# A change to a kernel

A Trainium2 kernel in raw Bass. Each change is traced through the code before it is run; then its result is given, and at the end why.

## The inputs

The reference program's inputs, by name, type and shape:

~~~text
L0_attn_hidden_states: float32 [4, 1024, 128]
L0_attn_w_q: float32 [1024, 128]
L0_attn_w_k: float32 [256, 128]
L0_attn_w_v: float32 [256, 128]
L0_attn_w_o: float32 [128, 1024]
L0_attn_w_kgen: float32 [3, 128]
L0_attn_b_kgen: float32 [3]
L0_attn_w_conv: float32 [128, 1, 3]
L0_attn_b_conv: float32 [128]
L0_ffn_Wr: float32 [128, 8]
L0_ffn_br: float32 [8]
L0_ffn_W1: float32 [8, 128, 512]
L0_ffn_b1: float32 [8, 512]
L0_ffn_W2: float32 [8, 512, 128]
L0_ffn_b2: float32 [8, 128]
L1_attn_Wqkv: float32 [1536, 128]
L1_attn_Wo: float32 [128, 512]
L1_ffn_router_w: float32 [128, 16]
L1_ffn_router_b: float32 [16]
L1_ffn_w1: float32 [16, 128, 256]
L1_ffn_b1: float32 [16, 256]
L1_ffn_w2: float32 [16, 256, 128]
L1_ffn_b2: float32 [16, 128]
~~~

## The kernel

This version passes the check below. Parts that the changes do not touch are left out, as marked.

~~~python
from contextlib import ExitStack
import numpy as np
import concourse.bass as bass
from concourse import mybir
F32, BF16, F16, U32 = (mybir.dt.float32, mybir.dt.bfloat16, mybir.dt.float16, mybir.dt.uint32)
ALU = mybir.AluOpType
ACT = mybir.ActivationFunctionType
AX = mybir.AxisListType.X
P = 128
BANK = 512
START = 1
EPS = 1e-5
def gated_layers(nc, x_in, w_q, w_k, w_v, w_o, w_kgen, b_kgen, w_conv, b_conv,
                 wr0, br0, w1_0, b1_0, w2_0, b2_0, w_qkv, w_o1, wr1, br1, w1_1, b1_1, w2_1, b2_1,
                 pos_t, out):
    B, S, C = x_in.shape
    D = 64
    NH = w_q.shape[0] // D
    NKV = w_k.shape[0] // D
    REP = NH // NKV
    T = S // P
    NT = B * T
    HALF = T // 2
    NCH = S // D
# ... lines 25 to 28 left out
    NH1 = w_o1.shape[1] // D
    SCALE = float(D) ** -0.5
# ... lines 31 to 39 left out
    with ctx:
# ... lines 41 to 44 left out
        ps = ctx.enter_context(nc.psum_tensor("ps", [P, 8, BANK], F32))
        x_sb = sb("x_sb", [P, NT, C])
        xnt = sb("xnt", [P, B, S + 2])
        big1 = sb("big1", [P, 2, 8, BANK])
        big2 = sb("big2", [P, T, NH * D])
        wt = sb("wt", [P, WCOLS])
        hcur = sb("hcur", [P, S])
        g_cur = sb("g_cur", [P, T, C])
        kst = sb("kst", [P, NKV, S], F16)
        kst2 = sb("kst2", [P, NKV, S], F16)
        vbd = sb("vbd", [P, NKV, T, OC])
        qhi = [sb(f"qhi{i}", [P, S], F16) for i in range(2)]
        q2 = [sb(f"q2{i}", [P, S], F16) for i in range(2)]
        wq_dup = [sb(f"wq_dup{i}", [P, P]) for i in range(2)]
        wk_dup = sb("wk_dup", [P, NKV, P])
        weighted_sb = [sb(f"weighted{i}", [P, NCH, D]) for i in range(2)]
# ... lines 61 to 94 left out
        pos2 = vcur[:].rearrange("p t c -> p (t c)")[:, 0:S]
# ... lines 96 to 124 left out
        s_psum, s_max, mhi_ready, m_ready, mt_psum, mt_ready = named(
            "s_psum", "s_max", "mhi_ready", "m_ready", "mt_psum", "mt_ready")
        st_psum, e_ready, pv_psum, inv_ready, sumw_ready, coef_ready, weighted_a, weighted_b, weighted = named(
            "st_psum", "e_ready", "pv_psum", "inv_ready", "sumw_ready", "coef_ready", "weighted_a",
            "weighted_b", "weighted")
        tree_step, chunks_summed, total_ready = named("tree_step", "chunks_summed", "total_ready")
        tinv_ready, att_normed, at_psum, at_ready, y_psum, prod_ready, x_ready = named(
            "tinv_ready", "att_normed", "at_psum", "at_ready", "y_psum", "prod_ready", "x_ready")
# ... lines 133 to 136 left out
        up_psum, up_ready, down_psum, acc_ready, gate1_ready, pos_loaded, ones_ready, masks_ready = named(
            "up_psum", "up_ready", "down_psum", "acc_ready", "gate1_ready", "pos_loaded", "ones_ready",
            "masks_ready")
        h1_ready, v1_psum, v1_ready, w1_ready, qk_psum, qkf_ready, qk_hi, qk_ready = named(
            "h1_ready", "v1_psum", "v1_ready", "w1_ready", "qk_psum", "qkf_ready", "qk_hi", "qk_ready")
        s1_psum, s1_max, mhi1_ready, m1_ready, mt1_psum, mt1_ready, pv1_psum, inv1_ready, att1_ready = named(
            "s1_psum", "s1_max", "mhi1_ready", "m1_ready", "mt1_psum", "mt1_ready", "pv1_psum", "inv1_ready",
            "att1_ready")
        at1_psum, at1_ready, y1_psum, prod1_ready, x1_ready = named(
            "at1_psum", "at1_ready", "y1_psum", "prod1_ready", "x1_ready")
        flat1 = big1[:].rearrange("p a b c -> p (a b c)")
        flat2 = big2[:].rearrange("p a b -> p (a b)")
        up_w = flat1[:, 0:E1 * F1].rearrange("p (e f) -> p e f", e=E1)
        down_w = flat1[:, E1 * F1:2 * E1 * F1].rearrange("p (e f c) -> p e f c", e=E1, f=F1 // P)
        gate1 = flat2[:, 0:NT * C].rearrange("p (t c) -> p t c", c=C)
        att1 = flat2[:, NT * C:NT * C + T * NH1 * D].rearrange("p (t f) -> p t f", t=T)
# ... lines 153 to 161 stand in the diff
        wraw = big2[:].rearrange("p a b -> p (a b)")[:, 0:WCOLS]
        hmid = big2[:].rearrange("p a b -> p (a b)")[:, 0:F0 // P * S].rearrange("p (f t) -> p f t", f=F0 // P)
        MROWS = slice(D, D + 32)
        mt_ps = ps[:, 7, :].bitcast(F16)[:, 0:P]
        o_ps = ps[:, 4:7, 0:3 * OC].rearrange("p a (b c) -> p a b c", c=D + 1)
        s_ps = ps[:, 0:2, :].rearrange("p a b -> p (a b)")
        W1B = S // BANK
        def wide(ap, n):
            shape = list(ap.shape) + [n]
            return ap.unsqueeze(len(ap.shape)).to_broadcast(shape)
# ... lines 172 to 185 left out
        def each_head1(eng, b, do):
            with eng.Fori(0, NH1 // 2 - 1) as g:
                for p in range(2):
                    do(b * NH1 + g * 2 + p, g * 2 + p, p, 3)
            for p in range(2):
                do(b * NH1 + NH1 - 2 + p, NH1 - 2 + p, p, 1 - p)
# ... lines 192 to 197 left out
        def _(sp):
# ... lines 199 to 231 left out
            sp.dma_start(pos2[0:D, :], pos_t).then_inc(pos_loaded, 16)
            sp.dma_start(pos2[D:P, :], pos_t).then_inc(pos_loaded, 16)
            sp.wait_ge(xt_psum, 2 * B * W1B)
# ... lines 235 to 243 left out
        def _(pool):
# ... lines 245 to 255 left out
            nc.gpsimd.memset(kst2[:], 0.0)
            nc.gpsimd.memset(q2[0][:], 0.0)
            nc.gpsimd.memset(q2[1][:], 0.0).then_inc(zeros_ready, 1)
# ... lines 259 to 266 left out
            pool.nop().then_inc(chunks_summed, 2)
            pool.wait_ge(w_copied, WCOLS // BANK)
            for kv in range(NKV):
                wk = wt[:, col["k"] + kv * D:col["k"] + (kv + 1) * D]
                nc.gpsimd.tensor_copy(wk_dup[:, kv, 0:D], wk)
                last = nc.gpsimd.tensor_copy(wk_dup[:, kv, D:P], wk)
            last.then_inc(wk_ready, 1)
            def stage_wq(H, g, j, p):
                pool.nop(nofuse=True)
                src = wt[:, bass.ds(col["q"] + g * REP * D + j * D, D)]
                nc.gpsimd.tensor_copy(wq_dup[p][:, 0:D], src)
                nc.gpsimd.tensor_copy(wq_dup[p][:, D:P], src).then_inc(wq_ready, 1)
            with pool.Fori(0, B) as b:
# ... lines 280 to 282 left out
                def head(H, g, j, left):
                    if left >= 2:
                        pool.wait_ge(q_psum, START + H + 1)
                        stage_wq(H + 2, g, j + 2, j % 2)
                    for t in range(T):
                        n = H * T + t
                        w = weighted_sb[t % 2]
                        pool.wait_ge(weighted, START + n + 1)
                        nc.gpsimd.tensor_tensor(w[:, 0:8, :], w[:, 0:8, :], w[:, 8:16, :], ALU.add).then_inc(tree_step, 1)
                        pool.wait_ge(tree_step, n * 3 + 1)
                        nc.gpsimd.tensor_tensor(w[:, 0:4, :], w[:, 0:4, :], w[:, 4:8, :], ALU.add).then_inc(tree_step, 1)
                        pool.wait_ge(tree_step, n * 3 + 2)
                        nc.gpsimd.tensor_tensor(w[:, 0:2, :], w[:, 0:2, :], w[:, 2:4, :], ALU.add).then_inc(tree_step, 1)
                        pool.wait_ge(tree_step, n * 3 + 3)
                        nc.gpsimd.tensor_tensor(big2[:, t, bass.ds(g * REP * D + j * D, D)], w[:, 0, :], w[:, 1, :],
                                                ALU.add).then_inc(chunks_summed, 1)
                each_head(pool, b, head)
            pool.wait_ge(x_ready, B * T)
            chain(pool_step, nc.gpsimd.memset(kst2[MROWS, 0:2, :], 1.0), pool, step)
            nc.gpsimd.memset(v1[:, :, :, D:D + 1], 1.0).then_inc(ones_ready, 1)
            with pool.Fori(0, B) as b:
                def stage_qk(H, h, p):
                    pool.nop(nofuse=True)
                    for i, dst in enumerate((wq_dup[p][:], wk_dup[:, p, :])):
                        src = wt[:, bass.ds(col["qkv"] + h * 3 * D + i * D, D)]
# ... lines 308 to 319 stand in the diff
        def _(act):
            for started in (g_ready, mt_ready, mt1_ready):
                act.nop().then_inc(started, START)
            def norm_act(L):
                for b in range(B):
                    act.wait_ge(centered, L * B + b + 1)
                    nc.scalar.activation(sq[:, b * T:(b + 1) * T, :], xn[:, b * T:(b + 1) * T, :],
                                         ACT.Square).then_inc(squared, 1)
                for b in range(B):
                    act.wait_ge(var_ready, L * B + b + 1)
                    nc.scalar.activation(stat[:, 3, b * T:(b + 1) * T], stat[:, 2, b * T:(b + 1) * T],
                                         ACT.Sqrt).then_inc(std_ready, 1)
                for u in range(B * W1B):
                    act.wait_ge(xt_psum, L * B * W1B + u + 1)
                    nc.scalar.copy(xnt[:, u // W1B, bass.ds(1 + u % W1B * BANK, BANK)], ps[:, u % 2, :]).then_inc(xt_copied, 1)
            norm_act(0)
            for u in range(WCOLS // BANK):
                act.wait_ge(w_psum, u + 1)
                nc.scalar.copy(wt[:, u * BANK:(u + 1) * BANK], ps[:, 2 + u % 2, :]).then_inc(w_copied, 1)
# ... lines 339 to 342 left out
            with act.Fori(0, B) as b:
                def q_leading(H, p):
                    act.wait_ge(q_psum, START + H + 1)
                    nc.scalar.mul(qhi[p][:], s_ps, SCALE).then_inc(q_hi, 1)
                def max_rows(H, p, half):
                    act.wait_ge(mt_psum, START + H * 2 + half + 1)
                    for t in range(HALF):
                        c0 = half * BANK + t * P
                        last = nc.scalar.copy(q2[p][MROWS, c0:c0 + P], mt_ps[32 * t:32 * t + 32, :])
# ... lines 352 to 361 left out
                for u in range(F0 // P * W1B):
                    f, half = u // W1B, u % W1B
                    act.wait_ge(f1_psum, b * 8 + u + 1)
                    nc.scalar.activation(hmid[:, f, half * BANK:(half + 1) * BANK], ps[:, u % 2, :], ACT.Relu,
                                         bias=b1e[:, f:f + 1]).then_inc(f1_ready, 1)
                act.wait_ge(prod_ready, START + b * T)
# ... lines 368 to 370 left out
                for kv in range(NKV):
                    act.wait_ge(k_psum, b * NKV + kv + 1)
                    k_ps = ps[:, 2 * (kv % 2):2 * (kv % 2) + 2, :].rearrange("p a b -> p (a b)")
                    nc.scalar.copy(kst[:, kv, :], k_ps)
                    nc.scalar.copy(kst2[0:D, kv, :], k_ps[0:D]).then_inc(k_hi, 1)
                for t in range(T):
                    act.wait_ge(v_psum, b * T + t + 1)
                    v_ps = ps[:, 4 + t % 2, 0:NKV * D].rearrange("p (k d) -> p k d", d=D)
                    nc.scalar.copy(vbd[0:D, :, t, 0:D], v_ps[0:D])
                    nc.scalar.copy(vbd[D:P, :, t, D + 1:OC - 1], v_ps[D:P]).then_inc(v_ready, 1)
                def take_values(g):
                    for t in (0, HALF):
                        nc.scalar.copy(vcur[:, t:t + HALF, :], vbd[:, g, t:t + HALF, :]).then_inc(vcur_ready, 1)
# ... lines 384 to 389 left out
                def head(H, g, j, left):
                    p = j % 2
                    max_rows(H, p, 1)
                    for t in range(T):
                        if t < HALF:
                            exps(H, 1, (2 * t, 2 * t + 1), H * T)
                        elif left >= 1:
# ... lines 397 to 399 left out
                        if t == HALF and left >= 2:
                            q_leading(H + 2, j % 2)
                    if j == REP - 1 and left >= 1:
# ... lines 403 to 405 left out
                for t in range(T):
# ... lines 407 to 410 left out
                    nc.scalar.copy(att_t[t % 2][:].rearrange("p a b -> p (a b)"), a_ps).then_inc(at_ready, 1)
# ... lines 412 to 414 left out
            for u in range(NT // 4):
                act.wait_ge(ct_psum, u + 1)
                nc.scalar.copy(att_t[u % 2][0:E1, 0:4, :].rearrange("p a b -> p (a b)"), ps[0:E1, u % 2, :]).then_inc(ct_ready, 1)
                act.wait_ge(b2_psum, u + 1)
                nc.scalar.copy(gate1[:, 4 * u:4 * u + 4, :].rearrange("p a b -> p (a b)"), ps[:, 2 + u % 2, :]).then_inc(b2_ready, 1)
            with act.Fori(0, NT // 4) as k:
                for e in range(E1):
                    for f in range(F1 // P):
                        u = k * E1 * 2 + e * 2 + f
                        act.wait_ge(up_psum, u + 1)
                        nc.scalar.activation(mid1[:, e % 4, f, :], ps[:, 2 * (e % 2) + f, :], ACT.Gelu,
                                             bias=b1_sb[:, f, e:e + 1]).then_inc(up_ready, 1)
            act.wait_ge(acc_ready, START + NT // 4 * E1 * 4)
            nc.scalar.activation(gate1, gate1, ACT.Silu).then_inc(gate1_ready, 1)
            with act.Fori(0, B) as b:
# ... lines 430 to 443 stand in the diff
                        c0 = half * BANK + t * P
                        last = nc.scalar.copy(q2[p][MROWS, c0:c0 + P], mt_ps[32 * t:32 * t + 32, :])
                    last.then_inc(mt1_ready, 1)
                def exps1(H, units, tiles_done=None):
                    for half, blk in units:
                        u = H * NU + unit_index(half, blk)
                        act.wait_ge(st_psum1, u + 1)
                        if tiles_done is not None:
                            act.wait_ge(pv1_psum, START + tiles_done)
# ... lines 453 to 460 stand in the diff
                    max_rows1(H, p, 1)
                    for t in range(T):
                        if t < HALF:
                            exps1(H, UNITS[1][2 * t:2 * t + 2], H * T)
                        elif left >= 1:
# ... lines 466 to 473 stand in the diff
                    if t >= 2:
                        act.wait_ge(y1_psum, b * T + t - 1)
                    nc.scalar.copy(att_t[t % 2][:, 0:4, :].rearrange("p a b -> p (a b)"), ps[:, t % 2, :]).then_inc(at1_ready, 1)
# ... lines 477 to 484 stand in the diff
            do(nc.vector.tensor_copy(ident_h[:], ident[:]))
            do(nc.vector.tensor_reduce(row_chunk[:], ident[:].rearrange("p (s c) -> p c s", c=16), AX, ALU.add))
            nc.vector.tensor_copy(ident_f16[:], ident[:])
            dve.wait_ge(zeros_ready, 1)
            for kv in range(NKV):
                last = nc.vector.tensor_copy(kst2[MROWS, kv, :].rearrange("p (c k) -> p c k", k=D),
                                             wide(row_chunk[MROWS, :], D))
            last.then_inc(spread_ready, 1)
            do(nc.vector.memset(ps[:, 6, 2 * OC:3 * OC], 0.0))
            do(nc.vector.memset(o_ps[:, 2, 4:6, D:D + 1], 1.0))
            def norm_dve(L):
                bs = lambda b: slice(b * T, (b + 1) * T)
                for b in range(B):
                    if L == 0:
                        dve.wait_ge(x_loaded[b], 16)
                    do(nc.vector.tensor_reduce(stat[:, 0, bs(b)], x_sb[:, bs(b), :], AX, ALU.add))
                    do(nc.vector.tensor_scalar(stat[:, 1, bs(b)], stat[:, 0, bs(b)], 1.0 / C, None, ALU.mult))
                    nc.vector.tensor_tensor(xn[:, bs(b), :], x_sb[:, bs(b), :], wide(stat[:, 1, bs(b)], C),
                                            ALU.subtract).then_inc(centered, 1)
                for b in range(B):
                    dve.wait_ge(squared, L * B + b + 1)
                    do(nc.vector.tensor_reduce(stat[:, 0, bs(b)], sq[:, bs(b), :], AX, ALU.add))
                    nc.vector.tensor_scalar(stat[:, 2, bs(b)], stat[:, 0, bs(b)], 1.0 / C, EPS, ALU.mult,
                                            ALU.add).then_inc(var_ready, 1)
                for b in range(B):
# ... lines 510 to 512 left out
                    nc.vector.tensor_tensor(xn[:, bs(b), :], xn[:, bs(b), :], wide(stat[:, 0, bs(b)], C),
                                            ALU.mult).then_inc(normed, 1)
            norm_dve(0)
            for b in range(B):
                dve.wait_ge(xt_copied, W1B * (b + 1))
                do(nc.vector.tensor_reduce(stat[:, 1, b:b + 1], xnt[:, b, 1:S + 1], AX, ALU.add))
            nc.vector.tensor_scalar(ctx_mean[:], stat[:, 1, 0:B], 1.0 / S, None, ALU.mult).then_inc(ctx_ready, 1)
            dve.wait_ge(route_psum, 1)
            for b in range(B):
                do(nc.vector.tensor_tensor(route[:, b, :], ps[0:1, 5, b * E0:(b + 1) * E0], br0_sb[:], ALU.add))
# ... lines 523 to 529 left out
            for b in range(B):
                do(nc.vector.tensor_scalar(conv_wg[:, b, 0:3], conv_w[:], gate[:, b:b + 1], None, ALU.mult))
                do(nc.vector.tensor_tensor(conv_wg[:, b, 3:4], conv_b[:], gate[:, b:b + 1], ALU.mult))
            with dve.Fori(0, B) as b:
                wg = lambda k: conv_wg[:, b, k:k + 1]
                nc.vector.tensor_scalar(hcur[:], xnt[:, b, 1:S + 1], wg(1), wg(3), ALU.mult, ALU.add).then_inc(conv_step, 1)
                dve.wait_ge(conv_step, b * 2 + 1)
                nc.vector.scalar_tensor_tensor(out=hcur[:], in0=xnt[:, b, 0:S], scalar=wg(0), in1=hcur[:],
                                               op0=ALU.mult, op1=ALU.add).then_inc(conv_step, 1)
                dve.wait_ge(conv_step, b * 2 + 2)
                nc.vector.scalar_tensor_tensor(out=hcur[:], in0=xnt[:, b, 2:S + 2], scalar=wg(2), in1=hcur[:],
                                               op0=ALU.mult, op1=ALU.add).then_inc(conv_ready, 1)
                for kv in range(NKV):
                    dve.wait_ge(k_hi, b * NKV + kv + 1)
                    k_ps = ps[:, 2 * (kv % 2):2 * (kv % 2) + 2, :].rearrange("p a b -> p (a b)")
                    nc.vector.tensor_tensor(kst[D:P, kv, :], k_ps[D:P], kst[D:P, kv, :], ALU.subtract).then_inc(k_ready, 1)
                def q_rest(H, p):
                    dve.wait_ge(q_hi, H + 1)
                    nc.vector.scalar_tensor_tensor(out=q2[p][0:D, :], in0=s_ps[0:D], scalar=SCALE, in1=qhi[p][0:D, :],
                                                   op0=ALU.mult, op1=ALU.subtract).then_inc(q_ready, 1)
                def maxima(H, t):
                    dve.wait_ge(s_psum, H * T + t + 1)
                    if t % HALF == 0:
                        dve.wait_ge(m_ready, START + H * 2 + t // HALF)
                    nc.vector.tensor_reduce(negm[:, t % HALF, :], s_ps.rearrange("p (c k) -> p c k", k=D), AX,
                                            ALU.max, negate=True).then_inc(s_max, 1)
                    if t % HALF == HALF - 1:
# ... lines 557 to 562 left out
                        nc.vector.tensor_tensor(mhl[:, :, 16:32], negm[:], mhl[:, :, 0:16], ALU.subtract).then_inc(m_ready, 1)
# ... lines 564 to 567 left out
                def head(H, g, j, left):
                    for t in range(T):
                        n = H * T + t
                        w, sw = weighted_sb[t % 2], sumw[j % 2]
# ... lines 572 to 575 left out
                        nc.vector.tensor_tensor(places(sw[:, t, :]), z, places(zinv[:]), ALU.mult).then_inc(sumw_ready, 1)
                        dve.wait_ge(sumw_ready, n + 1)
                        nc.vector.tensor_tensor(coef[:], sw[:, t, :], zinv[:], ALU.mult).then_inc(coef_ready, 1)
                        dve.wait_ge(coef_ready, n + 1)
                        dve.wait_ge(chunks_summed, n + 1)
                        nc.vector.tensor_tensor(w[:, 12:16, :], o_ps[:, 2, 0:4, 0:D], wide(coef[:, 12:16], D),
                                                ALU.mult).then_inc(weighted_a, 1)
                        nc.vector.tensor_tensor(w[:, 0:6, :], o_ps[:, 0, :, 0:D], wide(coef[:, 0:6], D),
                                                ALU.mult).then_inc(weighted_b, 1)
                        nc.vector.tensor_tensor(w[:, 6:12, :], o_ps[:, 1, :, 0:D], wide(coef[:, 6:12], D),
                                                ALU.mult).then_inc(weighted, 1)
                        if left >= 1:
                            maxima(H + 1, t)
                        if t == HALF and left >= 2:
                            q_rest(H + 2, j % 2)
                    nc.vector.tensor_reduce(total[:, bass.ds(g * REP + j, 1), :].rearrange("p a t -> p (a t)"),
                                            sw[:, :, 0:NCH], AX, ALU.add).then_inc(total_ready, 1)
                each_head(dve, b, head)
                dve.wait_ge(total_ready, (b + 1) * NH)
                nc.vector.tensor_scalar(tinv[:], total[:], 1e-9, None, ALU.add).then_inc(tinv_ready, 1)
# ... lines 596 to 599 left out
                for t in range(T):
                    heads = big2[:, t, :].rearrange("p (h d) -> p h d", d=D)
                    nc.vector.tensor_tensor(heads, heads, wide(tinv[:, :, t], D), ALU.mult).then_inc(att_normed, 1)
                dve.wait_ge(g_ready, START + ((b + 1) * T))
                for t in range(T):
                    dve.wait_ge(y_psum, b * T + t + 1)
                    nc.vector.tensor_tensor(prod[t % 2][:], ps[:, 4 + t % 2, 0:C], g_cur[:, t, :], ALU.mult).then_inc(prod_ready, 1)
                    dve.wait_ge(prod_ready, START + b * T + t + 1)
                    xt = x_sb[:, bass.ds(b * T + t, 1), :].rearrange("p a c -> p (a c)")
                    nc.vector.tensor_tensor(xt, xt, prod[t % 2][:], ALU.add).then_inc(x_ready, 1)
# ... lines 610 to 617 left out
            do(nc.vector.tensor_tensor(rt[0], logits, rb, ALU.add))
            do(nc.vector.tensor_reduce(row, rt[0], AX, ALU.max))
            nc.vector.tensor_tensor(rt[0], rt[0], wide(row, E1), ALU.subtract).then_inc(shifted, 1)
            dve.wait_ge(r_exp, 1)
            do(nc.vector.tensor_reduce(stat[:, 1, :], rt[1], AX, ALU.add))
            do(nc.vector.reciprocal(stat[:, 2, :], stat[:, 1, :]))
            do(nc.vector.tensor_tensor(rt[2], rt[1], wide(stat[:, 2, :], E1), ALU.mult))
# ... lines 625 to 631 left out
            do(nc.vector.tensor_reduce(stat[:, 3, :], rt[3], AX, ALU.add))
            one_dim = lambda ap: ap.rearrange("p t e -> p (t e)")
            do(nc.vector.tensor_tensor_scan(one_dim(rt[5]), one_dim(carry[:]), one_dim(rt[4]), 0.0, ALU.mult, ALU.add))
            do(nc.vector.tensor_tensor(rt[5], rt[5], wide(stat[:, 3, :], E1), ALU.add))
            do(nc.vector.tensor_scalar(rt[6], rt[5], 4.0, None, ALU.is_le))
            do(nc.vector.tensor_tensor(rt[4], rt[4], rt[6], ALU.mult))
            do(nc.vector.tensor_tensor(rt[3], rt[3], rt[4], ALU.add))
            do(nc.vector.tensor_tensor(rt[2], rt[2], rt[3], ALU.mult))
            do(nc.vector.tensor_reduce(stat[:, 1, :], rt[2], AX, ALU.add))
            do(nc.vector.reciprocal(stat[:, 2, :], stat[:, 1, :]))
            nc.vector.tensor_tensor(share[:], rt[2], wide(stat[:, 2, :], E1), ALU.mult).then_inc(share_ready, 1)
            dve.wait_ge(share_ready, 1)
            dve.wait_ge(b2_ready, NT // 4)
            with dve.Fori(0, NT // 4) as k:
                for e in range(E1):
                    dve.wait_ge(down_psum, k * E1 + e + 1)
                    for t in range(4):
                        n = k * E1 * 4 + e * 4 + t
                        whole = gate1[:, bass.ds(k * 4 + t, 1), :].rearrange("p a c -> p (a c)")
                        src = whole if e == 0 else acc[:, t, :]
                        dst = whole if e == E1 - 1 else acc[:, t, :]
                        if e > 0:
                            dve.wait_ge(acc_ready, START + n - 3)
                        nc.vector.scalar_tensor_tensor(
                            out=dst, in0=ps[:, 4 + e % 2, t * C:(t + 1) * C],
                            scalar=share[:, bass.ds(k * 4 + t, 1), e:e + 1].rearrange("p a c -> p (a c)"), in1=src,
# ... lines 658 to 677 stand in the diff
                        dve.wait_ge(m1_ready, START + H * 2 + t // HALF)
                    nc.vector.tensor_reduce(negm1[:, t % HALF, :], s_ps[:, 0:(t + 1) * P], AX, ALU.max,
                                            negate=True).then_inc(s1_max, 1)
                    if t % HALF == HALF - 1:
                        n = H * 2 + t // HALF
                        dve.wait_ge(s1_max, H * T + t + 1)
                        dve.wait_ge(mt1_psum, START + n)
                        nc.vector.tensor_scalar(mhl[:, :, 0:1], negm1[:], F16_MAX, -F16_MAX, ALU.min,
                                                ALU.max).then_inc(mhi1_ready, 1)
# ... lines 687 to 696 stand in the diff
                        dve.wait_ge(pv1_psum, START + n + 1)
                        nc.vector.reciprocal(zinv1[:, t:t + 1], ps[:, 4 + t % 2, D:D + 1]).then_inc(inv1_ready, 1)
                        if left >= 1:
                            maxima1(H + 1, t)
# ... lines 701 to 708 stand in the diff
                    dve.wait_ge(y1_psum, b * T + t + 1)
                    gt = gate1[:, bass.ds(b * T + t, 1), :].rearrange("p a c -> p (a c)")
                    nc.vector.tensor_tensor(prod[t % 2][:], ps[:, 4 + t % 2, 0:C], gt, ALU.mult).then_inc(prod1_ready, 1)
                    dve.wait_ge(prod1_ready, b * T + t + 1)
                    xt = x_sb[:, bass.ds(b * T + t, 1), :].rearrange("p a c -> p (a c)")
                    nc.vector.tensor_tensor(xt, xt, prod[t % 2][:], ALU.add).then_inc(x1_ready, 1)
        @block.tensor
        def _(pe):
            for started in (q_psum, pv_psum, mt_psum, qk_psum, mt1_psum, pv1_psum):
                pe.nop().then_inc(started, START)
            def norm_pe(L):
                for u in range(B * W1B):
                    pe.wait_ge(normed, L * B + u // W1B + 1)
                    if u >= 2:
                        pe.wait_ge(xt_copied, L * B * W1B + u - 1)
# ... lines 724 to 729 left out
            for u in range(WCOLS // BANK):
# ... lines 731 to 748 left out
            pe.wait_ge(xt_copied, B * W1B)
            pe.wait_ge(w_copied, WCOLS // BANK)
            pe.wait_ge(conv_ready, 1)
            pe.wait_ge(zeros_ready, 1)
            with pe.Fori(0, B) as b:
                pe.wait_ge(expert_loaded, b * 64 + 64)
                for u in range(F0 // P * W1B):
                    f, half = u // W1B, u % W1B
                    if u >= 2:
                        pe.wait_ge(f1_ready, b * 8 + u - 1)
                    nc.tensor.matmul(ps[:, u % 2, :], w1e[:, f * P:(f + 1) * P],
                                     xnt[:, b, bass.ds(1 + half * BANK, BANK)], start=True, stop=True).then_inc(f1_psum, 1)
# ... lines 761 to 771 left out
                for kv in range(NKV):
# ... lines 773 to 776 left out
                    for i in range(W1B):
                        last = nc.tensor.matmul(ps[:, 2 * (kv % 2) + i, :], wk_dup[:, kv, :],
                                                hcur[:, i * BANK:(i + 1) * BANK], start=True, stop=True)
                    last.then_inc(k_psum, 1)
                for t in range(T):
                    if t >= 2:
                        pe.wait_ge(v_ready, b * T + t - 1)
                    nc.tensor.matmul(ps[:, 4 + t % 2, 0:NKV * D], hcur[:, t * P:(t + 1) * P],
                                     wt[:, col["v"]:col["v"] + NKV * D], start=True, stop=True).then_inc(v_psum, 1)
                def queries(H, p):
                    pe.wait_ge(wq_ready, H + 1)
                    for i in range(W1B):
                        last = nc.tensor.matmul(ps[:, i, :], wq_dup[p][:], hcur[:, i * BANK:(i + 1) * BANK],
                                                start=True, stop=True)
                    last.then_inc(q_psum, 1)
                def scores(H, g, p, t, wait):
                    if wait:
                        pe.wait_ge(s_max, H * T + t)
                    for i in range(W1B):
                        last = nc.tensor.matmul(ps[:, i, :], qhi[p][:, t * P:(t + 1) * P],
                                                kst[:, g, i * BANK:(i + 1) * BANK], start=True, stop=True)
                    last.then_inc(s_psum, 1)
                def turn_maxima(H, half):
                    pe.wait_ge(m_ready, START + H * 2 + half + 1)
                    pe.wait_ge(mt_ready, START + H * 2 + half)
                    nc.tensor.transpose(mt_ps, mhl[:].rearrange("p a b -> p (a b)"), ident_f16[:]).then_inc(mt_psum, 1)
                def turned_scores(H, g, p, half, units, first=False):
                    for blk in units:
# ... lines 805 to 807 left out
                        if not (first and blk < 2):
                            pe.wait_ge(e_ready, u - 1)
                        dst = ps[:, 2 + blk % 2, :]
                        kb = kst[:, g, blk * P:(blk + 1) * P]
                        nc.tensor.matmul(dst, kb, qhi[p][:, half * BANK:(half + 1) * BANK], start=True, stop=False)
                        nc.tensor.matmul(dst, kst2[:, g, blk * P:(blk + 1) * P], q2[p][:, half * BANK:(half + 1) * BANK],
# ... lines 814 to 824 left out
                turned_scores(b * NH, 0, 0, 0, range(8), first=True)
                def head(H, g, j, left):
                    p = j % 2
                    g_next, p_next = (g, 1 - p) if j < REP - 1 else (g + 1, 1 - p)
                    for t in range(T):
                        n = H * T + t
                        for blk in range(T):
                            if blk == 0:
                                pe.wait_ge(weighted_a, START + n)
                            if blk == 2:
                                pe.wait_ge(weighted_b, START + n)
                            if blk == 5:
                                pe.wait_ge(weighted, START + n)
# ... lines 838 to 848 left out
                        if t == HALF and left >= 1:
                            turn_maxima(H + 1, 0)
                        if left >= 1:
                            if t == HALF + 1 and left >= 2:
                                pe.wait_ge(q_ready, H + 3)
                            scores(H + 1, g_next, p_next, t, True)
                        if t < HALF:
                            turned_scores(H, g, p, 1, (2 * t, 2 * t + 1))
                        elif left >= 1:
                            turned_scores(H + 1, g_next, p_next, 0, (2 * t - 8, 2 * t - 7))
                        if t == HALF and left >= 2:
# ... lines 860 to 866 stand in the diff
                    for f in range(8):
# ... lines 868 to 873 stand in the diff
                    for f in range(8):
                        last = nc.tensor.matmul(ps[:, 4 + t % 2, 0:C], att_t[t % 2][:, f, :],
                                                wt[:, col["o"] + f * P:col["o"] + (f + 1) * P],
                                                start=(f == 0), stop=(f == 7))
                    last.then_inc(y_psum, 1)
            norm_pe(1)
            pe.wait_ge(xt_copied, 2 * B * W1B)
            pe.wait_ge(pos_loaded, 16 * 7)
            tile = lambda n: xnt[:, n // T, 1 + n % T * P:1 + (n % T + 1) * P]
            for n in range(NT):
# ... lines 884 to 901 left out
            with pe.Fori(0, B) as b, pe.Fori(0, W1B) as half:
                k = b * W1B + half
                chunk = xnt[:, b, bass.ds(1 + half * BANK, BANK)]
# ... lines 905 to 911 left out
                def down(e):
                    n = k * E1 + e
                    pe.wait_ge(up_ready, n * 2 + 2)
                    if e >= 2:
                        pe.wait_ge(acc_ready, START + n * 4 - 4)
# ... lines 917 to 922 left out
                pe.wait_ge(acc_ready, START + k * E1 * 4)
# ... lines 924 to 927 left out
                    down(e)
            pe.wait_ge(ones_ready, 1)
            pe.wait_ge(acc_ready, START + NT // 4 * E1 * 4)
            with pe.Fori(0, B) as b:
                pe.wait_ge(h1_ready, b + 1)
                for t in range(T):
                    if t >= 2:
                        pe.wait_ge(v1_ready, b * T + t - 1)
                    wv = wt[:, col["qkv"]:col["qkv"] + NH1 * 3 * D].rearrange("p (h d) -> p h d", h=NH1)
# ... lines 937 to 948 stand in the diff
                    last_bank = t * P // BANK
                    for c in range(last_bank + 1):
                        n = min(BANK, (t + 1) * P - c * BANK)
                        last = nc.tensor.matmul(ps[:, c, 0:n], qhi[p][:, t * P:(t + 1) * P],
                                                kst[:, p, c * BANK:c * BANK + n], start=True, stop=(c < last_bank))
                    d = t * P % BANK
                    nc.tensor.matmul(ps[:, last_bank, d:d + P], ident_h[:], mask_qk[:], start=False,
                                     stop=True).then_inc(s1_psum, 1)
                def turn_maxima1(H, half):
                    pe.wait_ge(m1_ready, START + H * 2 + half + 1)
                    pe.wait_ge(mt1_ready, START + H * 2 + half)
                    nc.tensor.transpose(mt_ps, mhl[:].rearrange("p a b -> p (a b)"), ident_f16[:]).then_inc(mt1_psum, 1)
                def turned_scores1(H, p, units, first=False):
                    for half, blk in units:
                        u = H * NU + unit_index(half, blk)
                        c0 = unit_cols(half, blk)
                        if blk == 0 or (half, blk) == units[0]:
                            pe.wait_ge(mt1_ready, START + H * 2 + half + 1)
                        if not (first and blk < 2):
                            pe.wait_ge(e_ready1, u - 1)
                        dst = ps[:, 2 + blk % 2, c0:BANK]
                        kb = kst[:, p, blk * P:(blk + 1) * P]
                        q0 = half * BANK + c0
                        nc.tensor.matmul(dst, kb, qhi[p][:, q0:(half + 1) * BANK], start=True, stop=False)
                        last = nc.tensor.matmul(dst, kst2[:, p, blk * P:(blk + 1) * P], q2[p][:, q0:(half + 1) * BANK],
                                                start=False, stop=(blk < half * HALF))
                        if blk >= half * HALF:
                            last = nc.tensor.matmul(ps[:, 2 + blk % 2, c0:c0 + P], ident_h[:], mask_kq[:],
# ... lines 977 to 995 stand in the diff
                        half = t // HALF
                        pe.wait_ge(att1_ready, START + (n - 1 if t > 0 else n))
                        for blk in range(t + 1):
                            if t % HALF == 0:
                                pe.wait_ge(e_ready1, H * NU + unit_index(half, blk) + 1)
                            if t % HALF != 0 and blk == t:
                                pe.wait_ge(e_ready1, H * NU + unit_index(half, blk) + 1)
                            last = nc.tensor.matmul(ps[:, 4 + t % 2, 0:D + 1],
                                                    big1[:, half, blk, bass.ds(t % HALF * P, P)],
                                                    v1[:, bass.ds(h, 1), blk, :].rearrange("p a c -> p (a c)"),
                                                    start=(blk == 0), stop=(blk == t))
                        last.then_inc(pv1_psum, 1)
                        if t == 0:
                            turn_maxima1(H, 1)
# ... lines 1010 to 1028 stand in the diff
                        pe.wait_ge(at1_ready, b * T + t - 1)
# ... lines 1030 to 1035 stand in the diff
                    for f in range(4):
                        last = nc.tensor.matmul(ps[:, 4 + t % 2, 0:C], att_t[t % 2][:, f, :],
                                                wt[:, col["o1"] + f * P:col["o1"] + (f + 1) * P],
                                                start=(f == 0), stop=(f == 3))
                    last.then_inc(y1_psum, 1)
_INS = ['L0_attn_hidden_states', 'L0_attn_w_q', 'L0_attn_w_k', 'L0_attn_w_v', 'L0_attn_w_o', 'L0_attn_w_kgen',
        'L0_attn_b_kgen', 'L0_attn_w_conv', 'L0_attn_b_conv', 'L0_ffn_Wr', 'L0_ffn_br', 'L0_ffn_W1', 'L0_ffn_b1',
        'L0_ffn_W2', 'L0_ffn_b2', 'L1_attn_Wqkv', 'L1_attn_Wo', 'L1_ffn_router_w', 'L1_ffn_router_b', 'L1_ffn_w1',
        'L1_ffn_b1', 'L1_ffn_w2', 'L1_ffn_b2']
def position_table(seq, dim):
# ... lines 1046 to 1063 left out
~~~

## The check

Each version is built for the chip and then run in the instruction-level simulator with its race detector on. The run must end, and the outputs must be finite and agree with the reference within bounds. A version can fail by a data race, a semaphore race, a deadlock, NaN or inf, wrong values, a read of memory that it has not written, or a refusal by the build. The simulator fills memory that was never written with NaN and refuses most reads of bytes that still belong to an earlier tile.

## Change 1, to the kernel above

~~~diff
--- before.py
+++ after.py
@@ -153,9 +153,11 @@
         mid1 = flat2[:, NT * C:NT * C + 4 * 2 * BANK].rearrange("p (a f t) -> p a f t", a=4, f=F1 // P)
         rt = [flat2[:, NT * C + i * BANK:NT * C + (i + 1) * BANK].rearrange("p (t e) -> p t e", e=E1)
               for i in range(7)]
-        qkf = weighted_sb[0][:].rearrange("p a b -> p (a b)")
+        qkf = [w[:].rearrange("p a b -> p (a b)") for w in weighted_sb]
         v1 = vbd[:].rearrange("p k t c -> p (k t c)").rearrange("p (h t c) -> p h t c", h=NH1, t=T)
         NU = HALF + T
+        PARTS = [(0, 0), (1, 0), (0, 1), (1, 1)]
+        NP = len(PARTS)
         UNITS = [[(0, blk) for blk in range(HALF)], [(1, blk) for blk in range(T)]]
         xn = big1[:].rearrange("p a b c -> p (a b c)")[:, 0:NT * C].rearrange("p (t c) -> p t c", c=C)
         sq = big1[:].rearrange("p a b c -> p (a b c)")[:, NT * C:2 * NT * C].rearrange("p (t c) -> p t c", c=C)
@@ -308,12 +310,12 @@
                         nc.gpsimd.tensor_copy(dst[:, 0:D], src)
                         last = nc.gpsimd.tensor_copy(dst[:, D:P], src)
                     last.then_inc(w1_ready, 1)
-                pool.wait_ge(qk_psum, START + b * NH1 * 2)
+                pool.wait_ge(qk_psum, START + b * NH1 * NP)
                 stage_qk(b * NH1, 0, 0)
                 stage_qk(b * NH1 + 1, 1, 1)
                 def head1(H, h, p, left):
                     if left >= 2:
-                        pool.wait_ge(qk_psum, START + H * 2 + 2)
+                        pool.wait_ge(qk_psum, START + (H + 1) * NP)
                         stage_qk(H + 2, h + 2, p)
                 each_head1(pool, b, head1)
         @block.scalar
@@ -430,14 +432,15 @@
                 for t in range(T):
                     act.wait_ge(v1_psum, b * T + t + 1)
                     nc.scalar.copy(v1[:, :, t, 0:D], ps[:, 4 + t % 2, :].rearrange("p (h d) -> p h d", d=D)).then_inc(v1_ready, 1)
-                def leading(H, p):
-                    for i in range(2):
-                        act.wait_ge(qkf_ready, H * 2 + i + 1)
-                        if i == 0:
-                            nc.scalar.mul(qhi[p][:], qkf, SCALE).then_inc(qk_hi, 1)
-                        else:
-                            nc.scalar.copy(kst[:, p, :], qkf)
-                            nc.scalar.copy(kst2[0:D, p, :], qkf[0:D]).then_inc(qk_hi, 1)
+                def leading(H, p, i):
+                    which, half = PARTS[i]
+                    cols = slice(half * BANK, (half + 1) * BANK)
+                    act.wait_ge(qkf_ready, START + H * NP + i + 1)
+                    if which == 0:
+                        nc.scalar.mul(qhi[p][:, cols], qkf[0][:, cols], SCALE).then_inc(qk_hi, 1)
+                    else:
+                        nc.scalar.copy(kst[:, p, cols], qkf[1][:, cols])
+                        nc.scalar.copy(kst2[0:D, p, cols], qkf[1][0:D, cols]).then_inc(qk_hi, 1)
                 def max_rows1(H, p, half):
                     act.wait_ge(mt1_psum, START + H * 2 + half + 1)
                     for t in range(HALF):
@@ -453,8 +456,9 @@
                         c0 = unit_cols(half, blk)
                         nc.scalar.activation(big1[:, half, blk, c0:BANK], ps[:, 2 + blk % 2, c0:BANK],
                                              ACT.Exp).then_inc(e_ready1, 1)
-                leading(b * NH1, 0)
-                leading(b * NH1 + 1, 1)
+                for p in range(2):
+                    for i in range(NP):
+                        leading(b * NH1 + p, p, i)
                 max_rows1(b * NH1, 0, 0)
                 exps1(b * NH1, UNITS[0])
                 def head1(H, h, p, left):
@@ -466,8 +470,8 @@
                             if t == HALF:
                                 max_rows1(H + 1, 1 - p, 0)
                             exps1(H + 1, UNITS[0][t - HALF:t - HALF + 1], H * T + HALF)
-                        if t == T - 1 and left >= 2:
-                            leading(H + 2, p)
+                        if t >= HALF and left >= 2:
+                            leading(H + 2, p, t - HALF)
                 each_head1(act, b, head1)
                 for t in range(T):
                     act.wait_ge(at1_psum, b * T + t + 1)
@@ -477,8 +481,10 @@
         @block.vector
         def _(dve):
             step = [0]
-            for started in (prod_ready, m_ready, weighted, weighted_a, weighted_b, acc_ready, qk_ready, m1_ready, att1_ready):
+            for started in (prod_ready, m_ready, weighted, weighted_a, weighted_b, acc_ready, m1_ready, att1_ready,
+                            qkf_ready):
                 dve.nop().then_inc(started, START)
+            dve.nop().then_inc(qk_ready, NP)
             def do(ins):
                 chain(dve_step, ins, dve, step)
             dve.wait_ge(ident_ready, 1)
@@ -658,20 +664,24 @@
                             op0=ALU.mult, op1=ALU.add).then_inc(acc_ready, 1)
             with dve.Fori(0, B) as b:
                 nc.vector.tensor_copy(hcur[:], xnt[:, b, 1:S + 1]).then_inc(h1_ready, 1)
-                def finish_qk(H, p):
-                    for i in range(2):
-                        n = H * 2 + i
-                        dve.wait_ge(qk_psum, START + n + 1)
-                        dve.wait_ge(qk_ready, START + n)
-                        nc.vector.tensor_tensor(qkf, s_ps, pos2, ALU.add).then_inc(qkf_ready, 1)
-                        dve.wait_ge(qk_hi, n + 1)
-                        if i == 0:
-                            nc.vector.scalar_tensor_tensor(out=q2[p][0:D, :], in0=qkf[0:D], scalar=SCALE,
-                                                           in1=qhi[p][0:D, :], op0=ALU.mult,
-                                                           op1=ALU.subtract).then_inc(qk_ready, 1)
-                        else:
-                            nc.vector.tensor_tensor(kst[D:P, p, :], qkf[D:P], kst[D:P, p, :],
-                                                    ALU.subtract).then_inc(qk_ready, 1)
+                def add_positions(H, i):
+                    which, half = PARTS[i]
+                    cols = slice(half * BANK, (half + 1) * BANK)
+                    dve.wait_ge(qk_psum, START + H * NP + i + 1)
+                    dve.wait_ge(qk_ready, NP + H * NP + i - NP + 1)
+                    nc.vector.tensor_tensor(qkf[which][:, cols], ps[:, 6, :], pos2[:, cols],
+                                            ALU.add).then_inc(qkf_ready, 1)
+                def rest(H, p, i):
+                    which, half = PARTS[i]
+                    cols = slice(half * BANK, (half + 1) * BANK)
+                    dve.wait_ge(qk_hi, H * NP + i + 1)
+                    if which == 0:
+                        nc.vector.scalar_tensor_tensor(out=q2[p][0:D, cols], in0=qkf[0][0:D, cols], scalar=SCALE,
+                                                       in1=qhi[p][0:D, cols], op0=ALU.mult,
+                                                       op1=ALU.subtract).then_inc(qk_ready, 1)
+                    else:
+                        nc.vector.tensor_tensor(kst[D:P, p, cols], qkf[1][D:P, cols], kst[D:P, p, cols],
+                                                ALU.subtract).then_inc(qk_ready, 1)
                 def maxima1(H, t):
                     dve.wait_ge(s1_psum, H * T + t + 1)
                     if t % HALF == 0:
@@ -687,10 +697,17 @@
                         dve.wait_ge(mhi1_ready, n + 1)
                         nc.vector.tensor_tensor(mhl[:, :, 16:17], negm1[:], mhl[:, :, 0:1],
                                                 ALU.subtract).then_inc(m1_ready, 1)
-                finish_qk(b * NH1, 0)
-                finish_qk(b * NH1 + 1, 1)
+                for i in range(NP + 1):
+                    if i < NP:
+                        add_positions(b * NH1, i)
+                    if i > 0:
+                        rest(b * NH1, 0, i - 1)
                 for t in range(T):
                     maxima1(b * NH1, t)
+                    if t < NP:
+                        add_positions(b * NH1 + 1, t)
+                    if 1 <= t <= NP:
+                        rest(b * NH1 + 1, 1, t - 1)
                 def head1(H, h, p, left):
                     for t in range(T):
                         n = H * T + t
@@ -701,8 +718,11 @@
                         dve.wait_ge(inv1_ready, n + 1)
                         nc.vector.tensor_scalar(att1[:, t, bass.ds(h * D, D)], ps[:, 4 + t % 2, 0:D], zinv1[:, t:t + 1],
                                                 None, ALU.mult).then_inc(att1_ready, 1)
-                    if left >= 2:
-                        finish_qk(H + 2, p)
+                        if left >= 2:
+                            if t < HALF:
+                                add_positions(H + 2, t)
+                            else:
+                                rest(H + 2, p, t - HALF)
                 each_head1(dve, b, head1)
                 dve.wait_ge(gate1_ready, 1)
                 for t in range(T):
@@ -860,7 +880,7 @@
                             pe.wait_ge(s_max, (H + 1) * T + t + 1)
                             queries(H + 2, p)
                 each_head(pe, b, head)
-                for t in range(T):
+                def turn_output(t):
                     pe.wait_ge(att_normed, b * T + t + 1)
                     if t >= 2:
                         pe.wait_ge(at_ready, b * T + t - 1)
@@ -868,6 +888,10 @@
                         last = nc.tensor.transpose(ps[:, 2 * (t % 2) + f // 4, bass.ds(f % 4 * P, P)],
                                                    big2[:, t, f * P:(f + 1) * P], ident[:])
                     last.then_inc(at_psum, 1)
+                turn_output(0)
+                for t in range(T):
+                    if t + 1 < T:
+                        turn_output(t + 1)
                     if t >= 2:
                         pe.wait_ge(prod_ready, START + b * T + t - 1)
                     pe.wait_ge(at_ready, b * T + t + 1)
@@ -937,12 +961,12 @@
                     nc.tensor.matmul(ps[:, 4 + t % 2, :], hcur[:, t * P:(t + 1) * P], wv[:, :, 2 * D:3 * D],
                                      start=True, stop=True).then_inc(v1_psum, 1)
                 def project(H, p, i):
+                    which, half = PARTS[i]
                     if i == 0:
                         pe.wait_ge(w1_ready, H + 1)
-                    for c in range(W1B):
-                        last = nc.tensor.matmul(ps[:, c, :], wq_dup[p][:] if i == 0 else wk_dup[:, p, :],
-                                                hcur[:, c * BANK:(c + 1) * BANK], start=True, stop=True)
-                    last.then_inc(qk_psum, 1)
+                    pe.wait_ge(qkf_ready, START + H * NP + i)
+                    nc.tensor.matmul(ps[:, 6, :], wq_dup[p][:] if which == 0 else wk_dup[:, p, :],
+                                     hcur[:, half * BANK:(half + 1) * BANK], start=True, stop=True).then_inc(qk_psum, 1)
                 def scores1(H, p, t, wait):
                     if wait:
                         pe.wait_ge(s1_max, H * T + t)
@@ -977,19 +1001,18 @@
                                                     start=False, stop=True)
                         last.then_inc(st_psum1, 1)
                 pe.wait_ge(v1_ready, (b + 1) * T)
-                project(b * NH1, 0, 0)
-                pe.wait_ge(qkf_ready, b * NH1 * 2 + 1)
-                project(b * NH1, 0, 1)
-                pe.wait_ge(qkf_ready, b * NH1 * 2 + 2)
-                project(b * NH1 + 1, 1, 0)
-                pe.wait_ge(qkf_ready, b * NH1 * 2 + 3)
-                project(b * NH1 + 1, 1, 1)
-                pe.wait_ge(qk_ready, START + b * NH1 * 2 + 4)
-                for t in range(T):
+                for i in range(NP):
+                    project(b * NH1, 0, i)
+                for t in range(T):
+                    if t % HALF == 0:
+                        pe.wait_ge(qk_ready, NP + b * NH1 * NP + (2 if t == 0 else NP))
                     scores1(b * NH1, 0, t, t > 0)
+                    if t < NP:
+                        project(b * NH1 + 1, 1, t)
                     if t == HALF - 1:
                         turn_maxima1(b * NH1, 0)
-                turned_scores1(b * NH1, 0, UNITS[0], first=True)
+                    if t >= HALF:
+                        turned_scores1(b * NH1, 0, UNITS[0][t - HALF:t - HALF + 1], first=True)
                 def head1(H, h, p, left):
                     for t in range(T):
                         n = H * T + t
@@ -1010,19 +1033,17 @@
                         if left >= 1:
                             if t == HALF:
                                 turn_maxima1(H + 1, 0)
+                            if t % HALF == 0:
+                                pe.wait_ge(qk_ready, NP + (H + 1) * NP + (2 if t == 0 else NP))
                             scores1(H + 1, 1 - p, t, True)
+                        if t < HALF and left >= 2:
+                            project(H + 2, p, t)
                         if t < HALF:
                             turned_scores1(H, p, UNITS[1][2 * t:2 * t + 2])
                         elif left >= 1:
                             turned_scores1(H + 1, 1 - p, UNITS[0][t - HALF:t - HALF + 1])
-                    if left >= 2:
-                        pe.wait_ge(s1_max, (H + 2) * T)
-                        project(H + 2, p, 0)
-                        pe.wait_ge(qkf_ready, (H + 2) * 2 + 1)
-                        project(H + 2, p, 1)
-                        pe.wait_ge(qk_ready, START + ((H + 2) * 2 + 2))
                 each_head1(pe, b, head1)
-                for t in range(T):
+                def turn_output1(t):
                     if t == 0:
                         pe.wait_ge(att1_ready, START + ((b + 1) * NH1 * T))
                     if t >= 2:
@@ -1030,6 +1051,10 @@
                     for f in range(4):
                         last = nc.tensor.transpose(ps[:, t % 2, f * P:(f + 1) * P], att1[:, t, f * P:(f + 1) * P], ident[:])
                     last.then_inc(at1_psum, 1)
+                turn_output1(0)
+                for t in range(T):
+                    if t + 1 < T:
+                        turn_output1(t + 1)
                     if t >= 2:
                         pe.wait_ge(prod1_ready, b * T + t - 1)
                     pe.wait_ge(at1_ready, b * T + t + 1)
~~~

### Trace

1. Hunks in order.
- Names: `qkf` becomes a list of two views (`weighted_sb[0]`, `[1]`); `PARTS` (q/k by half) and `NP` = 4 are added.
- Pool: `qk_psum` thresholds move from 2 to 4 per head.
- Scalar: `leading` goes per part; the prologue loops over it, and heads call it at t >= HALF.
- Vector starts: `qkf_ready` starts at 1, `qk_ready` at 4.
- Vector: `finish_qk` splits into `add_positions` and `rest`, reading bank 6 instead of `s_ps`.
- Tensor layer 0: `turn_output` runs one tile ahead (banks 0-3).
- Tensor layer 1: `project` writes bank 6; prologue and head are interleaved; end-of-head waits go.
- Tensor layer 1 output: `turn_output1` runs one tile ahead (banks 0, 1).

2. Shapes. The tree over `w[:, 8:16, :]` gives NCH = 16, so S = 1024, T = 8, HALF = 4, W1B = 2. Each `weighted_sb` has 16*64 = 1024 fp32 columns, so `qkf[which][:, cols]` with cols 0:512 or 512:1024 fits. A part's PSUM output is 512 fp32, exactly one 2 KiB bank. No tile is added.

3. Is bank 6 free in layer 1? Scores use 0 and 1, turned scores `2 + blk % 2`, values, PV and y `4 + t % 2`, maxima bank 7. Layer 0's `o_ps` used bank 6, but PE passes `acc_ready` at its final count before layer 1, which follows DVE's layer 0 reads. Within layer 1, `project` waits `qkf_ready >= START + H*NP + i`, met only when DVE has read the previous part. At H=0, i=1 this is 2, the start plus `add_positions(0,0)`. That closes the bank conflict and the overwrite.

4. Are the `qkf` slots reused safely? `add_positions(H,i)` waits `qk_ready >= H*4+i+1`. With initial 4, H=0 i=0 needs 1 (free), H=1 i=0 needs 5 (`rest(0,0)` complete), H=2 i=3 needs 12 (`rest(1,3)`). `rest` waits `qk_hi >= H*4+i+1`, so the scalar reader of the same columns finished too. The order of parts is the same in all four engines, and each of `qk_psum`, `qkf_ready`, `qk_hi`, `qk_ready` has one incrementing engine.

5. Is `weighted_sb[1]`, newly taken, still in use from layer 0? Its last user is Pool's tree at t=7. The four additions chain through `tree_step`; the output goes to `big2` with `chunks_summed`. DVE normalises `big2` afterwards; the wait preceding that is in left-out lines, but those `big2` bytes need the last `chunks_summed`, and PE's, Scalar's and DVE's layer 1 work all follow `x_ready`. Nothing printed uses the buffer between. Every part is written before `leading` or `rest` reads it.

6. Operands. `add_positions` has one PSUM input and one SBUF input; `rest` reads two SBUF inputs both starting at 0, or both at D, so the quadrant warning in the Trainium skill's VectorE page is not triggered. Scalar reads SBUF and writes fp16 SBUF. GpSimd does not touch PSUM.

7. Do `leading` and `rest` for H+2 overwrite what head H still reads? Both share parity p. Scalar reaches `leading(H+2, p, 0)` at t=4, after `exps1(H, UNITS[1][2*t:2*t+2], ...)` at t=0..3 waited `st_psum1` for all eight units. Those matmuls are the last PE readers of `qhi[p]`, `kst[:, p]`, `kst2[:, p]`, `q2[p]`, as the scores of H ran in head H-1. `rest` follows through `qk_hi`. At b=1 the prologue's `leading` for p=1 comes after all of b=0's exps. Safe.

8. Are readers late enough? `scores1(H+1, t=0)` waits `qk_ready` for two parts: (0,0) and (1,0), query and key half 0. For t < 4 it reads `qhi` columns below 512 and `kst` columns below 512. At t=4 the wait is for all four. `turned_scores1(H+1, UNITS[0])` begins at t=4 after that wait; `UNITS[1]` of H+1 comes a head later. In the prologue the turned units likewise begin at t=4. `rest` increments only after the scalar copies to `kst2`, so one count covers both engines' writes.

9. Weights. Pool restages `wq_dup[p]`, `wk_dup[:, p]` after `qk_psum >= START + (H+1)*NP`, all four parts of H. `project(H+2, ·, 0)` waits `w1_ready >= H+3`. Project(H) was issued in head H-2 or the prologue, so Pool is never blocked on the current head.

10. Prologue deadlock, H=0. PE issues project(0,0..3), each freed by an add. DVE runs add0, add1, rest0, and so on; Scalar serves `leading(0,0..3)`. PE then does scores t=0, project(1,0) on `qkf_ready` 5, scores t=1 on `s1_max` after DVE's maxima t=0, project(1,1) on 6, given by DVE's t=0 add. At t=3 project(1,3) precedes `turn_maxima1(0,0)`. Could Scalar, inside `leading(1,3)`, block the transposed maxima? It needs add(1,3), which DVE runs after maxima t=3; that needs only scores t=3. Then Scalar takes `max_rows1`, and the turned unit at PE t=4 gets `mt1_ready` 2. DVE's maxima at t=7 needs `mt1_psum` 2, issued at t=3. No cycle.

11. Middle head H, t=0..3. PE: PV, scores of H+1, project(H+2,t), turned. DVE adds part t at the end of its t, and PE's project at t+1 follows it. At t=4 DVE's `rest(H+2,p,0)` waits on Scalar, whose `leading` follows `max_rows1(H+1)` and `exps1(H+1)` unit 0. Those need `turn_maxima1(H+1,0)` (DVE maxima t=3) and turned unit 0 at PE t=4, behind scores(H+1,4), needing `s1_max` from DVE t=3. At t=5 PE needs maxima(H+1,4), which DVE ran before that `rest`. No return edge to DVE's blocked instruction exists.

12. Last heads: left=1 makes no projection and left=0 no scores either, in all engines alike. The adds and rests per batch are NH1*4 each, so the b=1 thresholds match. The removed `s1_max >= (H+2)*T` protected `s_ps` from projection, which no longer goes there.

13. Layer 0 output. `turn_output(t+1)` before y(t): for t=1 it waits `at_ready` b*T+1, copy 0, then overwrites banks 0 and 1. Copy t-1 can only need an older y for `att_t` reuse. The scalar wait there is left out, but layer 1's printed form `y1_psum, b * T + t - 1` is y(t-2). DVE issues all `att_normed` before y. First use of banks 2 and 3 follows PE's `e_ready` waits for the last PV.

14. Layer 1 output. Banks 0 and 1 at t=0 and 1: `att1_ready` at its total implies DVE finished the maxima. Copy t-1 needs y1(t-3), issued by then. At the end PE waits `at1_ready` b*T+8, so the next batch's scores, issued with no wait at t=0, find both banks read.

15. Weighing. No fault was found in reuse, counts or order. The riskiest new access is DVE's and PE's alternation on the single bank 6, closed by `pe.wait_ge(qkf_ready, START + H * NP + i)` together with the `qk_psum` wait. The residual doubt is left-out lines around `weighted_sb[1]` and the scalar side of the layer 0 output. The forecast is a pass.

Verdict before the run: it passes the check (chance of passing: 87 in 100).

### Result

The version passed the check.

## Why change 1 passed

A near version failed with a data race:

~~~text
PsumBankConflict: PSUM bank conflict (core 0): PE WRITE(ps) and the earlier DVE READ(ps) both use PSUM bank 4, partitions 0-31, and nothing orders them: the earlier instruction is DVE instruction #5041 and engine PE is only synchronized with DVE instructions through #5039.
[cut]
~~~

From that version to this one:

~~~diff
--- before.py
+++ after.py
@@ -1045,5 +1045,6 @@
                 each_head1(pe, b, head1)
                 def turn_output1(t):
-                    pe.wait_ge(att1_ready, START + ((b + 1) * NH1 * T - (T - 1 - t)))
+                    if t == 0:
+                        pe.wait_ge(att1_ready, START + ((b + 1) * NH1 * T))
                     if t >= 2:
                         pe.wait_ge(at1_ready, b * T + t - 1)
~~~

The place that the near version breaks is the hand-over of PSUM banks 4 and 5 from PV to the layer 1 output. The last head's PV for tile t writes `ps[:, 4 + t % 2, 0:D + 1]`, and DVE's reciprocal and `att1` multiply read it. Then y1(t) writes `ps[:, 4 + t % 2, 0:C]`.

`if t == 0: pe.wait_ge(att1_ready, START + ((b + 1) * NH1 * T))` makes PE wait for every `att1` multiply before the first transpose, so both banks have been read before y1(0).

The near version waited for the total minus `(T - 1 - t)`. With T = 8, the calls for tiles 0 and 1, which precede y1(0), ask for the total less 7 and less 6. PE's strongest earlier wait is PV's own `n - 1` at t = 7, which covers tiles up to 5. Tile 6, also in bank 4, is uncovered; `at1_ready` comes from Scalar and says nothing of it.

The message names bank 4, a PE write and a DVE read, with PE synchronized through #5039 and not #5041. Likely y1(0) against tile 6's read; the message names neither.

The code and the message decide this; the Trainium skill's PSUM page makes such an overlap a collision.

On a chip. No chip run of this version is shown, and a pass in the simulator leaves that open.

The trace in hindsight. The forecast was right. Two are loosely worded. In step 4 the parts run through three engines, and Pool only waits on their total. In step 14 the scores at t=0 skip only the `s1_max` wait, since a `qk_ready` wait stands before them.

Step 14 came nearest to the deciding line: it uses `att1_ready` at its total, but only to clear DVE's maxima from banks 0 and 1. It never asks who still reads bank 4 when y1(0) writes it, which is the pair the near version broke; step 15 ranked bank 6 as riskiest instead.

Step 5's wait before the `big2` normalisation, and step 13's `at_ready` copy and last PV waits, rested on left-out lines. The simulator pass settles those doubts for the checker only.

To carry over. When output transposes run one tile ahead and a wait on the producer is made per tile, check the banks that the following matmul writes as well as those the transpose writes: the waits before each write must cover the last reader of its bank.
